# A change to a kernel

A Trainium2 kernel in raw Bass. Each change is traced through the code before it is run; then its result is given, and at the end why.

## The inputs

From the reference program:

~~~python
kernel_name = 'mk_xattn_ffn_d2_seqx_r4_788ec7'
~~~

The reference program's inputs, by name, type and shape:

~~~text
x: float32 [32, 128, 512]
ctx_2048: float32 [32, 128, 512]
L0_xattn_w: float32 [512]
L0_xattn_u: float32 [512]
L0_ffn_Wa: float32 [512, 1536]
L0_ffn_Wp: float32 [512, 512]
L0_ffn_w_std: float32 [16]
L0_ffn_w_rec: float32 [16]
L1_xattn_Wi: float32 [1536, 16]
L1_xattn_bi: float32 [16]
L1_xattn_Wf: float32 [1536, 16]
L1_xattn_bf: float32 [16]
L1_xattn_ln_scale: float32 [512]
L1_ffn_gate_w: float32 [512, 32]
L1_ffn_w_gate: float32 [32, 512, 192]
L1_ffn_w_up: float32 [32, 512, 192]
L1_ffn_w_down: float32 [32, 192, 512]
~~~

## The kernel

This version passes the check below. Parts that the changes do not touch are left out, as marked.

~~~python
from contextlib import ExitStack
import concourse.bass as bass
from concourse import mybir
F32 = mybir.dt.float32
BF16 = mybir.dt.bfloat16
F16 = mybir.dt.float16
U32 = mybir.dt.uint32
ALU = mybir.AluOpType
ACT = mybir.ActivationFunctionType
AX = mybir.AxisListType
P = 128
NEG = -1.0e30
K_SHIFT = 16.0
ROUND = 1.5 * 2.0 ** 23
U_CAP = 70.0
def build(nc, x, ctx_in, w, u, Wa, Wp, w_std, w_rec, Wi, bi, Wf, bf, ln_scale, gate_w, w_gate, w_up,
          w_down, out, NB=None, NE=None):
    B, T, D = x.shape
    H = w_std.shape[0]
    R = 8
    DH = D // H
    DS = DH - R
    KC = D // P
    E = gate_w.shape[1]
    INTER = w_gate.shape[2]
    I2 = INTER - P
    CAP = 2 * (B * T * 8 // E)
    assert T == P and H == 16 and DH == 32 and KC == 4 and E == 32 and INTER == 192
    nb, ne = NB or B, NE or E
    THRESH = 0.1
    QSCALE = float(DH) ** -0.5
    TOK = B * T
    GROUP = 2 * P
    SLOTS = E * CAP
    COLS = SLOTS // P
    WSC = 256.0
    acc_d = nc.dram_tensor("acc_scratch", [TOK + GROUP, D], F32, kind="Internal").ap()
    z_d = nc.dram_tensor("z_scratch", [TOK + GROUP, D], F32, kind="Internal").ap()
    slot_d = nc.dram_tensor("slot_scratch", [SLOTS + P, 2], U32, kind="Internal").ap()
    with ExitStack() as whole:
        def sem(name):
            return whole.enter_context(nc.semaphore(name))
        def sbw(name, shape, dt=F32):
            return whole.enter_context(nc.sbuf_tensor(name, shape, dt))
        ps = whole.enter_context(nc.psum_tensor("ps", [P, 8, 512], F32))
        counts = sbw("counts", [P, E], U32)
        with ExitStack() as ctx:
            def sb(name, shape, dt=F32):
                return ctx.enter_context(nc.sbuf_tensor(name, shape, dt))
# ... lines 50 to 113 left out
            on = sb("on", [P, D])
# ... lines 115 to 176 left out
            zero = sb("zero", [P, 2 * D])
# ... lines 178 to 184 left out
            act_step = sem("act_step")
            dve_step = sem("dve_step")
            pool_step = sem("pool_step")
# ... lines 188 to 259 left out
            scratch_set = sem("scratch_set")
# ... lines 261 to 279 left out
            def _(sp):
# ... lines 281 to 288 left out
                for k in range(KC):
                    for j, (c0, l0) in enumerate([(0, v_end), (q_end, ql_end)]):
                        sp.dma_start(wqk[:, k, j, :, 0:DS],
                                     wa_v[:, k, c0:c0 + H * DS].rearrange("p (h d) -> p h d", h=H)).then_inc(wa_loaded, 16)
                        sp.dma_start(wraw[:, (2 * k + j) * H * R:(2 * k + j + 1) * H * R],
                                     wa_v[:, k, l0:l0 + H * R]).then_inc(wa_loaded, 16)
                sp.dma_start(wv[:, :, :], wa_v[:, :, k_end:v_end]).then_inc(wa_loaded, 16)
                sp.dma_start(wp[:, :, :], Wp.rearrange("(k p) n -> p k n", p=P)).then_inc(wa_loaded, 16)
                sp.wait_ge(zeros_ready, 1)
                sp.sem_inc(zeros_ready, -1)
                for t_ in (acc_d, z_d):
                    sp.dma_start(t_[TOK:TOK + GROUP, :].rearrange("(p a) d -> p (a d)", p=P), zero[:, :])\
                      .then_inc(scratch_set, 16)
                sp.dma_start(slot_d[0:SLOTS, :].rearrange("(p s) c -> p (s c)", p=P), blank)\
                  .then_inc(scratch_set, 16)
                sp.wait_ge(masks_ready, 1)
                sp.sem_inc(masks_ready, -1)
                for a, (W_, c0) in enumerate([(Wi, 0), (Wf, 32)]):
                    v_ = W_.rearrange("(j k p) n -> p j k n", j=3, p=P)
                    for k in range(KC):
                        sp.dma_start(wg[:, 0, k, c0:c0 + H], v_[:, 0, k, :]).then_inc(wg_loaded, 16)
                        sp.dma_start(wg[:, 1, k, c0:c0 + H], v_[:, 1, k, :]).then_inc(wg_loaded, 16)
                        sp.dma_start(cm[:, a, 0, k * H:(k + 1) * H], v_[:, 2, k, :]).then_inc(wg_loaded, 16)
                sp.dma_start(gbias[0:H, :], bi.rearrange("(h a) -> h a", a=1)).then_inc(wg_loaded, 16)
                sp.dma_start(gbias[32:32 + H, :], bf.rearrange("(h a) -> h a", a=1)).then_inc(wg_loaded, 16)
                sp.dma_start(lnsc[:, :], ln_scale.partition_broadcast(P)).then_inc(wg_loaded, 16)
                sp.dma_start(gw[:, :, :], gate_w.rearrange("(k p) e -> p k e", p=P)).then_inc(wg_loaded, 16)
                def load_x(i):
                    sp.wait_ge(x_free, 1)
                    sp.sem_inc(x_free, -1)
                    sp.dma_start(xt[:, :], x[bass.ds(i, 1)].rearrange("a p d -> p (a d)")).then_inc(x_loaded, 16)
                def load_ctx(i):
                    sp.wait_ge(ct_free, 1)
                    sp.sem_inc(ct_free, -1)
                    sp.dma_start(ct[:, :], ctx_in[bass.ds(i, 1)].rearrange("a p d -> p (a d)")).then_inc(ctx_loaded, 16)
                def store(i):
                    sp.wait_ge(x3_go, 1)
                    sp.sem_inc(x3_go, -1)
                    sp.dma_start(acc_d[bass.ds(i * P, P), :], x3[:, :]).then_inc(x3_stored, 16)
                load_x(1)
                load_ctx(1)
# ... lines 330 to 343 left out
            def _(pool):
# ... lines 345 to 369 left out
                pool.affine_select(out=ind[:, :, :], in_=ind[:, :, :], compare_op=ALU.not_equal, fill=1.0, base=0,
                                   pattern=[[-1, 4], [-4, 4]], channel_multiplier=1).then_inc(pool_step, 1)
                pool.wait_ge(pool_step, 1)
                pool.sem_inc(pool_step, -1)
                pool.affine_select(out=bd[32:32 + H, :, :, :], in_=bd[32:32 + H, :, :, :],
                                   compare_op=ALU.not_equal, fill=1.0, base=0,
                                   pattern=[[-1, 4], [-4, 4], [0, T]], channel_multiplier=1).then_inc(pool_step, 1)
                pool.wait_ge(pool_step, 1)
                pool.sem_inc(pool_step, -1)
# ... lines 379 to 392 left out
                pool.iota(blank.bitcast(mybir.dt.int32).rearrange("p (a s c) -> p a s c", s=2, c=2)[:, :, :, 0],
                          pattern=[[0, COLS // 2], [P, 2]], base=TOK, channel_multiplier=1).then_inc(pool_step, 1)
                pool.wait_ge(pool_step, 1)
                pool.sem_inc(pool_step, -1)
# ... lines 397 to 407 left out
                def hold_ctx():
                    pool.wait_ge(ctx_used, 1)
                    pool.sem_inc(ctx_used, -1)
                    pool.tensor_copy(vTk[:, :, :], vT[:, :, :])
                    pool.tensor_copy(ctk[:, :], ct[:, :]).then_inc(pool_step, 1)
                    pool.wait_ge(pool_step, 1)
                    pool.sem_inc(pool_step, -1)
                    pool.sem_inc(ct_free, 1)
# ... lines 416 to 429 left out
                def second_residual():
# ... lines 431 to 436 left out
                    pool.sem_inc(x3_stored, -16)
                    pool.tensor_tensor(x3[:, :], x2[:, :], hw[:, :], ALU.add).then_inc(x3_ready, 1)
                def store_pairs():
                    pool.wait_ge(pairs_ready, 1)
                    pool.sem_inc(pairs_ready, -1)
                    for k in range(8):
                        pool.indirect_dma_start(out=slot_d[:, :], out_offset=bass.IndirectOffsetOnAxis(ap=slots[:, k:k + 1], axis=0),
                                                in_=pair[:, k, :], in_offset=None).then_inc(pairs_stored, 16)
                pool.wait_ge(tabs_ready, 1)
                pool.sem_inc(tabs_ready, -1)
                def pairs_done(n):
                    pool.wait_ge(pairs_stored, n * (16 * 8))
                    pool.sem_inc(pairs_free, 1)
                pool.wait_ge(scratch_set, 48)
                pool.sem_inc(scratch_set, -48)
                def step(ab, cd, pairs, ahead):
                    if ab:
                        hold_ctx()
                    if cd:
                        minus_running_max()
                    if ahead:
                        weigh_keys()
                    if pairs is not None:
                        store_pairs()
                    if ab:
                        spread_ctx()
                    if cd:
                        second_residual()
                    if pairs is not None:
                        pairs_done(pairs)
# ... lines 467 to 478 left out
            def _(act):
# ... lines 480 to 490 left out
                act.sem_inc(tab_parts, -1)
                act.activation(srl[:, 0:2, :], hs_[:, 0:2, :], ACT.Ln).then_inc(act_step, 1)
                act.wait_ge(act_step, 1)
                act.sem_inc(act_step, -1)
                act.activation(srl[:, 2:4, :], srl[:, 0:2, :], ACT.Exp, scale=0.5).then_inc(srs_ready, 1)
                def rstd_of(n, eps):
                    act.wait_ge((st0, st1, st2, st3)[n], 1)
                    act.sem_inc((st0, st1, st2, st3)[n], -1)
                    act.activation(lnv[n][:, :], mv[n][:, 1:2], ACT.Ln, bias=eps[:, :]).then_inc(act_step, 1)
                    act.wait_ge(act_step, 1)
                    act.sem_inc(act_step, -1)
                    act.activation(rstd[n][:, :], lnv[n][:, :], ACT.Exp, scale=-0.5).then_inc((rs0, rs1, rs2, rs3)[n], 1)
                def exp_k():
                    act.wait_ge(kT_ps, 1)
# ... lines 505 to 507 left out
                def vT_copy():
                    act.wait_ge(cT_ps, 1)
                    act.sem_inc(cT_ps, -1)
                    act.activation(vT[:, :, :].rearrange("p k t -> p (k t)"), ps[:, 0, :], ACT.Copy).then_inc(vT_ready, 1)
                def xnT_copy():
                    act.wait_ge(xnT_ps, 1)
                    act.sem_inc(xnT_ps, -1)
                    act.activation(xnT[:, :, :].rearrange("p k t -> p (k t)"), ps[:, 3, :], ACT.Copy).then_inc(xnT_ready, 1)
                def k_copy():
                    act.wait_ge(k_ps, 1)
                    act.sem_inc(k_ps, -1)
                    act.activation(ks[:, :, :].rearrange("p k t -> p (k t)"), ps[:, 1, :], ACT.Copy).then_inc(k_ready, 1)
                def v_copy():
                    act.wait_ge(v_ps, 1)
                    act.sem_inc(v_ps, -1)
                    act.activation(vs[:, :], ps[:, 2, :], ACT.Copy).then_inc(v_ready, 1)
                def exps(r):
                    act.wait_ge(nm_ready, 1)
# ... lines 526 to 537 left out
                def oT_copy():
                    act.wait_ge(oT_ps, 1)
                    act.sem_inc(oT_ps, -1)
                    act.activation(oT[:, :, :].rearrange("p k t -> p (k t)"), ps[:, 0, :], ACT.Copy).then_inc(oT_ready, 1)
                def qT_copy():
                    act.wait_ge(qT_ps, 1)
                    act.sem_inc(qT_ps, -1)
                    act.activation(qT[:, :, :].rearrange("p k t -> p (k t)"), ps[:, 4, :], ACT.Copy).then_inc(qT_ready, 1)
# ... lines 546 to 593 left out
                def step(ab, cd, before, ahead):
                    if cd:
                        rstd_of(2, eps5)
                        qT_copy()
                    if ab:
                        x1_copy()
                    if cd:
                        log_gates()
                    if ahead:
                        rstd_of(0, eps5)
                    if ab:
                        k_copy()
                    if ahead:
                        exp_k()
                        vT_copy()
                    if cd:
                        efm_part()
                        exp_log_d((0, 1))
                    if ab:
                        v_copy()
                    if cd:
                        exp_log_d((2, 3))
                    if ab:
                        exps(0)
                        exps(1)
                        exps(2)
                    if cd:
                        squares()
                    if ab:
                        pT_copy(1)
                    if cd:
                        head_rstd()
                    if ab:
                        exps(3)
                        pT_copy(3)
                    if ahead:
                        rstd_of(1, eps5)
                    if cd:
                        rstd_of(3, eps5)
                    if ahead:
                        xnT_copy()
                    if cd:
                        zT_copy(before)
                    if ab:
                        oT_copy()
                    if cd:
                        router_exp()
# ... lines 641 to 855 left out
            def _(dve):
# ... lines 857 to 907 left out
                def flat(t):
                    return t[:, :, :].rearrange("p k t -> p (k t)")
# ... lines 910 to 913 left out
                def key_norm():
                    norm(0, xt[:, :], kn[:, :], kn_ready)
# ... lines 916 to 1057 left out
                def wide(t, n):
                    return t[:, :].unsqueeze(2).to_broadcast([P, H, n])
# ... lines 1060 to 1176 left out
                def step(ab, cd, pairs, ahead):
                    if cd:
                        stats(2, x2[:, :])
                    if pairs:
                        take_places()
                    if cd:
                        norm(2, x2[:, :], qn[:, :], qn_ready)
                    if ab:
                        q_copy()
                    if ahead:
                        key_stats()
                    if pairs:
                        make_pairs()
                    if ahead:
                        key_norm()
                    if cd:
                        gate_sums()
                        decayed_scores((0, 1))
                    if ahead:
                        wkv_terms()
                        wkv_scans()
                    if cd:
                        decayed_scores((2, 3))
                    if ab:
                        row_max(0)
                        row_max(1)
                    if ahead:
                        wkv_ratio()
                    if cd:
                        normalize_heads()
                    if ab:
                        row_max(2)
                    if cd:
                        head_mean()
                    if ab:
                        pT_copy(0)
                        row_max(3)
                    if cd:
                        head_var()
                        head_norm()
                    if ab:
                        pT_copy(2)
                    if ahead:
                        first_residual()
                    if cd:
                        third_stats()
                    if ahead:
                        norm(1, x1n[:, :], xn[:, :], xn_ready)
                    if cd:
                        third_norm()
                    if ab:
                        divide_by_row_sums()
                    if cd:
                        router_max()
                        choose()
                    if ab:
                        add_attention()
                    if ahead:
                        dve.sem_inc(x1_go, 1)
# ... lines 1236 to 1251 left out
                dve.sem_inc(cnt_ps, -1)
                dve.tensor_scalar(cntf[:, :], ps[:, 7, 0:E], float(CAP), 1.0, ALU.min, ALU.max).then_inc(dve_step, 1)
                dve.wait_ge(dve_step, 1)
                dve.sem_inc(dve_step, -1)
# ... lines 1256 to 1261 left out
                dve.sem_inc(pairs_free, -1)
        with ExitStack() as ctx:
            def sb(name, shape, dt=F32):
                return ctx.enter_context(nc.sbuf_tensor(name, shape, dt))
            NGRP = CAP // GROUP
            USUAL = NGRP // 2 + 1
            ident = sb("ident2", [P, P])
            zero_i = sb("zero_i", [P, P])
            wst = sb("wst", [P, KC, 2 * INTER])
            wdst = sb("wdst", [P, 2, D])
            wh = sb("wh", [P, 2, KC, 2 * INTER], F16)
            wl = sb("wl", [P, 2, KC, 2 * INTER], F16)
            dh = sb("dh", [P, 2, 2, D], F16)
            dl = sb("dl", [P, 2, 2, D], F16)
            slot_t = sb("slot_t", [P, COLS, 2], U32)
            rare_rows = sb("rare_rows", [P, 2], U32)
            rows_now = sb("rows_now", [P, 2], U32)
            wts_now = sb("wts_now", [P, 2])
            m_add = sb("m_add", [P, 2], U32)
            xg = [sb(f"xg{b}", [P, 2, D]) for b in range(USUAL)]
            xh = sb("xh", [P, KC, GROUP], F16)
            xl = sb("xl", [P, KC, GROUP], F16)
            s1 = sb("s1", [P, GROUP])
            s2 = sb("s2", [I2, GROUP])
            h1 = sb("h1", [P, GROUP])
            h2 = sb("h2", [I2, GROUP])
            hh1 = sb("hh1", [P, GROUP], F16)
            hx2 = sb("hx2", [P, GROUP], F16)
            hl1 = sb("hl1", [P, GROUP], F16)
            y = sb("y", [P, 2, D])
            w_loaded = sem("w_loaded")
            w_staged = sem("w_staged")
            hi_ready = sem("hi_ready")
            hi_down_ready = sem("hi_down_ready")
            slots_loaded = sem("slots_loaded")
            wh_ready0 = sem("wh_ready0")
# ... lines 1298 to 1310 left out
            s_ready = sem("s_ready")
            hx2_ready = sem("hx2_ready")
            hh1_ready = sem("hh1_ready")
            hl1_ready = sem("hl1_ready")
            y_ps = sem("y_ps")
            wy_ready = [sem(f"wy_ready{h}") for h in range(2)]
            added = [sem(f"added{h}") for h in range(2)]
            copied = sem("copied")
            id_ready = sem("id_ready")
            slots_ready = sem("slots_ready")
            all_added = sem("all_added")
            wh_ready = (wh_ready0, wh_ready1)
            block2 = ctx.enter_context(nc.Block())
            def pairs_of_experts(eng, expert):
                with eng.Fori(0, ne // 2 - 1) as i:
                    for j in range(2):
                        expert(2 * i + j, j, True)
                for j in range(2):
                    expert(ne - 2 + j, j, j == 0)
            def count_of(eng, e):
                return eng.value_load(counts[0:1, bass.ds(e, 1)], min_val=1, max_val=CAP)
            def rolled_groups(eng, n, group):
                with eng.Fori(2, USUAL) as g:
                    with eng.If(n > g * GROUP):
                        group(g)
                with eng.If(n > USUAL * GROUP):
                    with eng.Fori(USUAL, NGRP) as g:
                        with eng.If(n > g * GROUP):
                            group(g)
            def written_out_groups(eng, n, group):
                for g in range(2, USUAL):
                    with eng.If(n > g * GROUP):
                        group(g, g)
                with eng.If(n > USUAL * GROUP):
                    with eng.Fori(USUAL, NGRP) as g:
                        with eng.If(n > g * GROUP):
                            group(g, 1)
            @block2.sync
            def _(sp):
                def load(e):
                    for src, c1_, c2_ in ((w_gate, 0, 2 * P), (w_up, P, 2 * P + I2)):
                        v_ = src[bass.ds(e, 1)].rearrange("a (k p) n -> p (a k) n", p=P)
                        sp.dma_start(wst[:, :, c1_:c1_ + P], v_[:, :, 0:P]).then_inc(w_loaded, 16)
                        sp.dma_start(wst[:, :, c2_:c2_ + I2], v_[:, :, P:INTER]).then_inc(w_loaded, 16)
                    v_ = w_down[bass.ds(e, 1)].rearrange("a i d -> (a i) d")
                    sp.dma_start(wdst[:, 0, :], v_[0:P, :]).then_inc(w_loaded, 16)
                    sp.dma_start(wdst[0:I2, 1, :], v_[P:INTER, :]).then_inc(w_loaded, 16)
                sp.dma_start(slot_t[:, :, :], slot_d[0:SLOTS, :].rearrange("(p s) c -> p s c", p=P)).then_inc(slots_loaded, 16)
                load(0)
                with sp.Fori(1, ne) as e:
                    sp.wait_ge(w_staged, 1)
                    sp.sem_inc(w_staged, -1)
                    load(e)
                sp.wait_ge(w_staged, 1)
                sp.sem_inc(w_staged, -1)
                sp.wait_ge(all_added, 1)
                sp.sem_inc(all_added, -1)
                sp.dma_start(out.rearrange("b t d -> (b t) d"), acc_d[0:TOK, :]).then_inc(copied, 16)
                sp.wait_ge(copied, 16)
            @block2.gpsimd
            def _(pool):
                def gather(b, rows):
                    pool.wait_ge(rows_free[b], 1)
                    pool.sem_inc(rows_free[b], -1)
                    for h in range(2):
                        pool.indirect_dma_start(out=xg[b][:, h, :], out_offset=None, in_=z_d[:, :],
                                                in_offset=bass.IndirectOffsetOnAxis(ap=rows(h), axis=0)).then_inc(landed[b], 16)
                def add_rows():
                    for h in range(2):
                        pool.wait_ge(wy_ready[h], 1)
                        pool.sem_inc(wy_ready[h], -1)
                        pool.indirect_dma_start(out=acc_d[:, :], out_offset=bass.IndirectOffsetOnAxis(ap=m_add[:, h:h + 1], axis=0),
                                                in_=y[:, h, :], in_offset=None, compute_op=ALU.add).then_inc(added[h], 16)
                def group(col, b):
                    gather(b, lambda h: slot_t[:, col + h, 0:1])
                    add_rows()
                def rare_group(col):
                    pool.tensor_copy(rare_rows[:, :], slot_t[:, bass.ds(col, 2), 0]).then_inc(pool_step, 1)
                    pool.wait_ge(pool_step, 1)
                    pool.sem_inc(pool_step, -1)
                    gather(1, lambda h: rare_rows[:, h:h + 1])
                    add_rows()
                def expert(e):
                    c0 = e * (CAP // P)
                    group(c0, 0)
                    group(c0 + 2, 1)
                    n = pool.value_load(counts[0:1, e:e + 1], min_val=1, max_val=CAP)
                    for g in range(2, USUAL):
                        with pool.If(n > g * GROUP):
                            group(c0 + 2 * g, g)
                    with pool.If(n > USUAL * GROUP):
                        with pool.Fori(USUAL, NGRP) as g:
                            with pool.If(n > g * GROUP):
                                rare_group(c0 + g * 2)
                pool.memset(zero_i[:, :], 0.0)
                for t_ in (hh1, hx2, hl1):
                    pool.memset(t_[:, :], 0.0)
                pool.memset(dh[:, 1, :, :], 0.0)
                pool.memset(dl[:, 1, :, :], 0.0)
                pool.memset(y[:, :, :], 0.0)
                pool.memset(wts_now[:, :], 0.0)
                for t_ in (m_add, rows_now):
                    pool.iota(t_[:, :].bitcast(mybir.dt.int32), pattern=[[P, 2]], base=TOK, channel_multiplier=1).then_inc(pool_step, 1)
                    pool.wait_ge(pool_step, 1)
                    pool.sem_inc(pool_step, -1)
                pool.affine_select(out=ident[:, :], in_=zero_i[:, :], compare_op=ALU.not_equal, fill=1.0, base=0,
                                   pattern=[[-1, P]], channel_multiplier=1).then_inc(pool_step, 1)
                pool.wait_ge(pool_step, 1)
                pool.sem_inc(pool_step, -1)
                pool.sem_inc(id_ready, 2)
                for b in range(USUAL):
                    pool.sem_inc(rows_free[b], 1)
                for h in range(2):
                    pool.sem_inc(wy_ready[h], 1)
                pool.wait_ge(slots_loaded, 16)
                pool.sem_inc(slots_loaded, -16)
                pool.sem_inc(slots_ready, 1)
                for e in range(ne):
                    expert(e)
                add_rows()
                add_rows()
            @block2.tensor
            def _(pe):
                n_landed = [pe.alloc_register(f"n_landed{b}") for b in range(USUAL)]
                for b in range(USUAL):
                    pe.reg_mov(n_landed[b], 0)
                def turn(b):
                    pe.reg_add(n_landed[b], n_landed[b], 32)
                    pe.wait_ge(landed[b], pe.snap(n_landed[b], min_val=32, max_val=32 * E * NGRP))
                    for bank, signal in ((0, rows_ps_act), (1, rows_ps_dve)):
                        for n in range(2):
# ... lines 1442 to 1446 left out
                def down(j, b=None):
                    pe.wait_ge(hx2_ready, 2)
                    pe.sem_inc(hx2_ready, -2)
                    for h in range(2):
                        o, t = ps[:, 5 + h, :], slice(h * P, h * P + P)
                        m = pe.matmul(o, hx2[:, t], dh[:, j, 1, :], start=True, stop=False)
                        if h == 0 and b is not None:
                            m.then_inc(rows_free[b], 1)
                        pe.matmul(o, hx2[0:I2, t], dl[0:I2, j, 1, :], start=False, stop=False)
                    pe.wait_ge(hh1_ready, 1)
                    pe.sem_inc(hh1_ready, -1)
                    for h in range(2):
                        o, t = ps[:, 5 + h, :], slice(h * P, h * P + P)
                        pe.matmul(o, hh1[:, t], dh[:, j, 0, :], start=False, stop=False)
                        pe.matmul(o, hh1[:, t], dl[:, j, 0, :], start=False, stop=False)
                    pe.wait_ge(hl1_ready, 1)
                    pe.sem_inc(hl1_ready, -1)
                    for h in range(2):
                        o, t = ps[:, 5 + h, :], slice(h * P, h * P + P)
                        pe.matmul(o, hl1[:, t], dh[:, j, 0, :], start=False, stop=True).then_inc(y_ps, 1)
                def gate_up(j):
                    def with_xh(c0, dst):
                        for k in range(KC):
                            pe.matmul(ps[:, dst, 0:GROUP], wh[:, j, k, c0:c0 + P], xh[:, k, :], start=(k == 0), stop=False)
                            pe.matmul(ps[:, dst, 0:GROUP], wl[:, j, k, c0:c0 + P], xh[:, k, :], start=False, stop=False)
                    def with_xl(c0, dst, signal):
                        for k in range(KC):
                            m = pe.matmul(ps[:, dst, 0:GROUP], wh[:, j, k, c0:c0 + P], xl[:, k, :], start=False,
# ... lines 1475 to 1487 left out
                    with_xl(P, 4, up_ps)
                def expert(e, j, more):
                    turn(0)
                    down(1 - j, 0)
                    pe.wait_ge(wh_ready[j], 1)
                    pe.sem_inc(wh_ready[j], -1)
                    gate_up(j)
                    def group(g, b):
                        turn(b)
                        down(j, b)
                        gate_up(j)
                    group(1, 1)
                    n = count_of(pe, e)
                    written_out_groups(pe, n, group)
# ... lines 1502 to 1504 left out
                pe.sem_inc(hh1_ready, 1)
                pe.sem_inc(hl1_ready, 1)
                pairs_of_experts(pe, expert)
                down(1)
            @block2.scalar
            def _(act):
                n_added = act.alloc_register("n_added")
                act.reg_mov(n_added, 0)
                def split_gate_up(j):
                    act.wait_ge(w_loaded, 96)
                    act.sem_inc(w_loaded, -96)
                    act.activation(wh[:, j, :, :], wst[:, :, :], ACT.Copy, scale=WSC).then_inc(hi_ready, 1)
                def split_down(j):
                    act.activation(dh[:, j, 0, :], wdst[:, 0, :], ACT.Copy, scale=WSC)
                    act.activation(dh[I2:2 * I2, j, 1, :], wdst[0:I2, 1, :], ACT.Copy, scale=WSC)
                    act.activation(dh[0:I2, j, 1, :], wdst[0:I2, 1, :], ACT.Copy, scale=WSC).then_inc(hi_down_ready, 1)
                def weigh():
                    act.reg_add(n_added, n_added, 16)
                    added_ = act.snap(n_added, min_val=16, max_val=16 * (E * NGRP + 2))
                    for h in range(2):
                        act.wait_ge(y_ps, 1)
                        act.sem_inc(y_ps, -1)
                        act.wait_ge(added[h], added_)
                        act.activation(m_add[:, h:h + 1], rows_now[:, h:h + 1], ACT.Copy)
                        act.activation(y[:, h, :], ps[:, 5 + h, :], ACT.Copy, scale=wts_now[:, h:h + 1]).then_inc((wy_ready[0], act_step)[h], 1)
                    act.wait_ge(act_step, 1)
                    act.sem_inc(act_step, -1)
                    act.sem_inc(wy_ready[1], 1)
                def note(col):
                    act.activation(rows_now[:, :], slot_t[:, bass.ds(col, 2), 0], ACT.Copy)
                    act.activation(wts_now[:, :], slot_t[:, bass.ds(col, 2), 1].bitcast(F32), ACT.Copy).then_inc(act_step, 1)
                    act.wait_ge(act_step, 1)
                    act.sem_inc(act_step, -1)
                def group(col, split=None):
                    act.wait_ge(rows_ps_act, 1)
                    act.sem_inc(rows_ps_act, -1)
                    act.activation(xh[:, 0:2, :], ps[:, 0, :].rearrange("p (k t) -> p k t", k=2), ACT.Copy).then_inc(xh_low_k, 1)
                    if split is not None:
                        split()
                    weigh()
                    note(col)
                    act.wait_ge(gate2_ps, 1)
                    act.sem_inc(gate2_ps, -1)
                    act.activation(s2[:, :], ps[0:I2, 3, 0:GROUP], ACT.Silu, scale=1.0 / WSC).then_inc(s2_ready, 1)
                    act.wait_ge(gate_ps, 1)
                    act.sem_inc(gate_ps, -1)
                    act.activation(s1[:, :], ps[:, 2, 0:GROUP], ACT.Silu, scale=1.0 / WSC).then_inc(s_ready, 1)
                def expert(e, j, more):
                    c0 = e * (CAP // P)
                    group(c0, (lambda: split_gate_up(1 - j)) if more else None)
                    group(c0 + 2, (lambda: split_down(1 - j)) if more else None)
                    n = count_of(act, e)
                    rolled_groups(act, n, lambda g: group(c0 + g * 2))
                act.preload_act_table_set("silu_and_others")
                split_gate_up(0)
                split_down(0)
                act.wait_ge(id_ready, 1)
                act.sem_inc(id_ready, -1)
                act.wait_ge(slots_ready, 1)
                act.sem_inc(slots_ready, -1)
                pairs_of_experts(act, expert)
                weigh()
                act.reg_add(n_added, n_added, 16)
                added_ = act.snap(n_added, min_val=16, max_val=16 * (E * NGRP + 2))
                for h in range(2):
                    act.wait_ge(added[h], added_)
                act.sem_inc(all_added, 1)
            @block2.vector
            def _(dve):
                def split_low(j):
                    dve.wait_ge(hi_ready, 1)
                    dve.sem_inc(hi_ready, -1)
                    dve.scalar_tensor_tensor(wl[:, j, :, :], wst[:, :, :], WSC, wh[:, j, :, :], ALU.mult, ALU.subtract)
                def split_low_down(j):
                    dve.wait_ge(hi_down_ready, 1)
                    dve.sem_inc(hi_down_ready, -1)
                    dve.scalar_tensor_tensor(dl[:, j, 0, :], wdst[:, 0, :], WSC, dh[:, j, 0, :], ALU.mult, ALU.subtract)
                    dve.scalar_tensor_tensor(dl[0:I2, j, 1, :], wdst[0:I2, 1, :], WSC, dh[0:I2, j, 1, :],
                                             ALU.mult, ALU.subtract).then_inc(dve_step, 1)
                    dve.wait_ge(dve_step, 1)
                    dve.sem_inc(dve_step, -1)
                    dve.sem_inc(wh_ready[j], 1)
                    dve.sem_inc(w_staged, 1)
                def gated(up, s, hi, hi_signal, full, low, low_signal):
                    dve.scalar_tensor_tensor(hi, up, 1.0 / WSC, s, ALU.mult, ALU.mult).then_inc(hi_signal, 1)
                    dve.scalar_tensor_tensor(full, up, 1.0 / WSC, s, ALU.mult, ALU.mult).then_inc(dve_step, 1)
                    dve.wait_ge(dve_step, 1)
                    dve.sem_inc(dve_step, -1)
                    dve.tensor_tensor(low, full, hi, ALU.subtract).then_inc(low_signal, 1)
                def group(split=None):
                    dve.wait_ge(rows_ps_dve, 1)
                    dve.sem_inc(rows_ps_dve, -1)
                    dve.tensor_copy(xh[:, 2:4, :], ps[:, 1, :].rearrange("p (k t) -> p k t", k=2)).then_inc(xh_high_k_pe, 1)
                    dve.wait_ge(xh_low_k, 1)
                    dve.sem_inc(xh_low_k, -1)
                    dve.sem_inc(xh_low_k_pe, 1)
                    dve.tensor_tensor(xl[:, 0:2, :], ps[:, 0, :].rearrange("p (k t) -> p k t", k=2), xh[:, 0:2, :],
                                      ALU.subtract).then_inc(dve_step, 1)
                    dve.wait_ge(dve_step, 1)
                    dve.sem_inc(dve_step, -1)
                    dve.tensor_tensor(xl[:, 2:4, :], ps[:, 1, :].rearrange("p (k t) -> p k t", k=2), xh[:, 2:4, :],
                                      ALU.subtract).then_inc(xl_ready, 1)
                    if split is not None:
                        split()
                    dve.wait_ge(s2_ready, 1)
                    dve.sem_inc(s2_ready, -1)
                    gated(ps[I2:2 * I2, 3, 0:GROUP], s2[:, :], hx2[0:I2, :], hx2_ready, h2[:, :], hx2[I2:2 * I2, :], hx2_ready)
                    dve.wait_ge(s_ready, 1)
                    dve.sem_inc(s_ready, -1)
                    dve.wait_ge(up_ps, 1)
                    dve.sem_inc(up_ps, -1)
                    gated(ps[:, 4, 0:GROUP], s1[:, :], hh1[:, :], hh1_ready, h1[:, :], hl1[:, :], hl1_ready)
                def expert(e, j, more):
                    group((lambda: split_low(1 - j)) if more else None)
                    group((lambda: split_low_down(1 - j)) if more else None)
                    n = count_of(dve, e)
                    rolled_groups(dve, n, lambda g: group())
                split_low(0)
                split_low_down(0)
                pairs_of_experts(dve, expert)
_INS = ['x', 'ctx_2048', 'L0_xattn_w', 'L0_xattn_u', 'L0_ffn_Wa', 'L0_ffn_Wp', 'L0_ffn_w_std', 'L0_ffn_w_rec',
        'L1_xattn_Wi', 'L1_xattn_bi', 'L1_xattn_Wf', 'L1_xattn_bf', 'L1_xattn_ln_scale', 'L1_ffn_gate_w',
        'L1_ffn_w_gate', 'L1_ffn_w_up', 'L1_ffn_w_down']
def kernel(**inputs):
# ... lines 1629 to 1634 left out
    for name in _INS:
        a = _np.ascontiguousarray(inputs[name])
        arrays[f"in_{name}_dram"] = a
        args.append(nc.dram_tensor(f"in_{name}_dram", a.shape, _mybir.dt.from_np(a.dtype), kind="ExternalInput").ap())
    out = nc.dram_tensor("out_0_dram", (32, 128, 512), _mybir.dt.float32, kind="ExternalOutput").ap()
# ... lines 1640 to 1643 left out
~~~

## The check

Each version is built for the chip and then run in the instruction-level simulator with its race detector on. The run must end, and the outputs must be finite and agree with the reference within bounds. A version can fail by a data race, a semaphore race, a deadlock, NaN or inf, wrong values, a read of memory that it has not written, or a refusal by the build. The simulator fills memory that was never written with NaN and refuses most reads of bytes that still belong to an earlier tile.

## Change 1, to the kernel above

~~~diff
--- before.py
+++ after.py
@@ -1265,19 +1265,19 @@
                 return ctx.enter_context(nc.sbuf_tensor(name, shape, dt))
             NGRP = CAP // GROUP
             USUAL = NGRP // 2 + 1
+            YBUF = 3
             ident = sb("ident2", [P, P])
             zero_i = sb("zero_i", [P, P])
-            wst = sb("wst", [P, KC, 2 * INTER])
+            wst = sb("wst", [P, KC, 2, INTER])
             wdst = sb("wdst", [P, 2, D])
             wh = sb("wh", [P, 2, KC, 2 * INTER], F16)
             wl = sb("wl", [P, 2, KC, 2 * INTER], F16)
             dh = sb("dh", [P, 2, 2, D], F16)
             dl = sb("dl", [P, 2, 2, D], F16)
             slot_t = sb("slot_t", [P, COLS, 2], U32)
-            rare_rows = sb("rare_rows", [P, 2], U32)
             rows_now = sb("rows_now", [P, 2], U32)
             wts_now = sb("wts_now", [P, 2])
-            m_add = sb("m_add", [P, 2], U32)
+            m_add = sb("m_add", [P, YBUF, 2], U32)
             xg = [sb(f"xg{b}", [P, 2, D]) for b in range(USUAL)]
             xh = sb("xh", [P, KC, GROUP], F16)
             xl = sb("xl", [P, KC, GROUP], F16)
@@ -1288,7 +1288,7 @@
             hh1 = sb("hh1", [P, GROUP], F16)
             hx2 = sb("hx2", [P, GROUP], F16)
             hl1 = sb("hl1", [P, GROUP], F16)
-            y = sb("y", [P, 2, D])
+            y = sb("y", [P, YBUF, 2, D])
             w_loaded = sem("w_loaded")
             w_staged = sem("w_staged")
             hi_ready = sem("hi_ready")
@@ -1314,13 +1314,16 @@
             hl1_ready = sem("hl1_ready")
             y_ps = sem("y_ps")
             wy_ready = [sem(f"wy_ready{h}") for h in range(2)]
-            added = [sem(f"added{h}") for h in range(2)]
+            added = [[sem(f"added{k}_{h}") for h in range(2)] for k in range(YBUF)]
             copied = sem("copied")
             id_ready = sem("id_ready")
             slots_ready = sem("slots_ready")
             all_added = sem("all_added")
             wh_ready = (wh_ready0, wh_ready1)
             block2 = ctx.enter_context(nc.Block())
+            PARTS = ((0, 2 * P, 0, P), (2 * P, 2 * INTER, P, INTER))
+            def in_parts(t, j, c0, c1):
+                return t[:, j, :, c0:c1].rearrange("p k (s n) -> p k s n", s=2)
             def pairs_of_experts(eng, expert):
                 with eng.Fori(0, ne // 2 - 1) as i:
                     for j in range(2):
@@ -1329,14 +1332,8 @@
                     expert(ne - 2 + j, j, j == 0)
             def count_of(eng, e):
                 return eng.value_load(counts[0:1, bass.ds(e, 1)], min_val=1, max_val=CAP)
-            def rolled_groups(eng, n, group):
-                with eng.Fori(2, USUAL) as g:
-                    with eng.If(n > g * GROUP):
-                        group(g)
-                with eng.If(n > USUAL * GROUP):
-                    with eng.Fori(USUAL, NGRP) as g:
-                        with eng.If(n > g * GROUP):
-                            group(g)
+            def y_buffer(g):
+                return YBUF - 1 if g == 0 else g % 2
             def written_out_groups(eng, n, group):
                 for g in range(2, USUAL):
                     with eng.If(n > g * GROUP):
@@ -1348,10 +1345,8 @@
             @block2.sync
             def _(sp):
                 def load(e):
-                    for src, c1_, c2_ in ((w_gate, 0, 2 * P), (w_up, P, 2 * P + I2)):
-                        v_ = src[bass.ds(e, 1)].rearrange("a (k p) n -> p (a k) n", p=P)
-                        sp.dma_start(wst[:, :, c1_:c1_ + P], v_[:, :, 0:P]).then_inc(w_loaded, 16)
-                        sp.dma_start(wst[:, :, c2_:c2_ + I2], v_[:, :, P:INTER]).then_inc(w_loaded, 16)
+                    for n, src in enumerate((w_gate, w_up)):
+                        sp.dma_start(wst[:, :, n, :], src[bass.ds(e, 1)].rearrange("a (k p) n -> p (a k) n", p=P)).then_inc(w_loaded, 16)
                     v_ = w_down[bass.ds(e, 1)].rearrange("a i d -> (a i) d")
                     sp.dma_start(wdst[:, 0, :], v_[0:P, :]).then_inc(w_loaded, 16)
                     sp.dma_start(wdst[0:I2, 1, :], v_[P:INTER, :]).then_inc(w_loaded, 16)
@@ -1375,42 +1370,60 @@
                     for h in range(2):
                         pool.indirect_dma_start(out=xg[b][:, h, :], out_offset=None, in_=z_d[:, :],
                                                 in_offset=bass.IndirectOffsetOnAxis(ap=rows(h), axis=0)).then_inc(landed[b], 16)
-                def add_rows():
+                n_added = [pool.alloc_register(f"n_scattered{k}") for k in range(YBUF)]
+                for k in range(YBUF):
+                    pool.reg_mov(n_added[k], 0)
+                def scatter(k, h):
+                    pool.indirect_dma_start(out=acc_d[:, :], out_offset=bass.IndirectOffsetOnAxis(ap=m_add[:, k, h:h + 1], axis=0),
+                                            in_=y[:, k, h, :], in_offset=None, compute_op=ALU.add).then_inc(added[k][h], 16)
+                def add_rows(k):
+                    pool.reg_add(n_added[k], n_added[k], 16)
                     for h in range(2):
                         pool.wait_ge(wy_ready[h], 1)
                         pool.sem_inc(wy_ready[h], -1)
-                        pool.indirect_dma_start(out=acc_d[:, :], out_offset=bass.IndirectOffsetOnAxis(ap=m_add[:, h:h + 1], axis=0),
-                                                in_=y[:, h, :], in_offset=None, compute_op=ALU.add).then_inc(added[h], 16)
-                def group(col, b):
+                        scatter(k, h)
+                def first_scatter(k):
+                    pool.reg_add(n_added[k], n_added[k], 16)
+                    for h in range(2):
+                        scatter(k, h)
+                def earlier_experts_added():
+                    n_ = [pool.snap(n_added[k], min_val=16, max_val=16 * (E * NGRP + 2)) for k in range(YBUF)]
+                    for k in range(YBUF):
+                        for h in range(2):
+                            pool.wait_ge(added[k][h], n_[k])
+                def gather_group(e, g, b):
+                    col = e * (CAP // P) + 2 * g
                     gather(b, lambda h: slot_t[:, col + h, 0:1])
-                    add_rows()
-                def rare_group(col):
-                    pool.tensor_copy(rare_rows[:, :], slot_t[:, bass.ds(col, 2), 0]).then_inc(pool_step, 1)
-                    pool.wait_ge(pool_step, 1)
-                    pool.sem_inc(pool_step, -1)
-                    gather(1, lambda h: rare_rows[:, h:h + 1])
-                    add_rows()
                 def expert(e):
-                    c0 = e * (CAP // P)
-                    group(c0, 0)
-                    group(c0 + 2, 1)
+                    gather_group(e, 1, 1)
+                    add_rows(y_buffer(0))
                     n = pool.value_load(counts[0:1, e:e + 1], min_val=1, max_val=CAP)
-                    for g in range(2, USUAL):
+                    with pool.If(n > 2 * GROUP):
+                        gather_group(e, 2, 2)
+                    if e + 1 < ne:
+                        gather_group(e + 1, 0, 0)
+                    earlier_experts_added()
+                    add_rows(y_buffer(1))
+                    for g in range(2, USUAL - 1):
                         with pool.If(n > g * GROUP):
-                            group(c0 + 2 * g, g)
-                    with pool.If(n > USUAL * GROUP):
-                        with pool.Fori(USUAL, NGRP) as g:
-                            with pool.If(n > g * GROUP):
-                                rare_group(c0 + g * 2)
+                            with pool.If(n > (g + 1) * GROUP):
+                                gather_group(e, g + 1, g + 1)
+                            add_rows(y_buffer(g))
+                    with pool.If(n > (USUAL - 1) * GROUP):
+                        add_rows(y_buffer(USUAL - 1))
+                    for g in range(USUAL, NGRP):
+                        with pool.If(n > g * GROUP):
+                            gather_group(e, g, 1)
+                            add_rows(y_buffer(g))
                 pool.memset(zero_i[:, :], 0.0)
                 for t_ in (hh1, hx2, hl1):
                     pool.memset(t_[:, :], 0.0)
                 pool.memset(dh[:, 1, :, :], 0.0)
                 pool.memset(dl[:, 1, :, :], 0.0)
-                pool.memset(y[:, :, :], 0.0)
+                pool.memset(y[:, :, :, :], 0.0)
                 pool.memset(wts_now[:, :], 0.0)
-                for t_ in (m_add, rows_now):
-                    pool.iota(t_[:, :].bitcast(mybir.dt.int32), pattern=[[P, 2]], base=TOK, channel_multiplier=1).then_inc(pool_step, 1)
+                for t_ in [m_add[:, k, :] for k in range(YBUF)] + [rows_now[:, :]]:
+                    pool.iota(t_.bitcast(mybir.dt.int32), pattern=[[P, 2]], base=TOK, channel_multiplier=1).then_inc(pool_step, 1)
                     pool.wait_ge(pool_step, 1)
                     pool.sem_inc(pool_step, -1)
                 pool.affine_select(out=ident[:, :], in_=zero_i[:, :], compare_op=ALU.not_equal, fill=1.0, base=0,
@@ -1420,15 +1433,16 @@
                 pool.sem_inc(id_ready, 2)
                 for b in range(USUAL):
                     pool.sem_inc(rows_free[b], 1)
-                for h in range(2):
-                    pool.sem_inc(wy_ready[h], 1)
+                first_scatter(y_buffer(0))
                 pool.wait_ge(slots_loaded, 16)
                 pool.sem_inc(slots_loaded, -16)
                 pool.sem_inc(slots_ready, 1)
+                gather_group(0, 0, 0)
+                first_scatter(1)
+                first_scatter(0)
                 for e in range(ne):
                     expert(e)
-                add_rows()
-                add_rows()
+                add_rows(y_buffer(0))
             @block2.tensor
             def _(pe):
                 n_landed = [pe.alloc_register(f"n_landed{b}") for b in range(USUAL)]
@@ -1508,25 +1522,32 @@
                 down(1)
             @block2.scalar
             def _(act):
-                n_added = act.alloc_register("n_added")
-                act.reg_mov(n_added, 0)
+                n_added = [act.alloc_register(f"n_added{k}") for k in range(YBUF)]
+                for k in range(YBUF):
+                    act.reg_mov(n_added[k], 0)
                 def split_gate_up(j):
-                    act.wait_ge(w_loaded, 96)
-                    act.sem_inc(w_loaded, -96)
-                    act.activation(wh[:, j, :, :], wst[:, :, :], ACT.Copy, scale=WSC).then_inc(hi_ready, 1)
+                    act.wait_ge(w_loaded, 64)
+                    act.sem_inc(w_loaded, -64)
+                    for c0, c1, n0, n1 in PARTS:
+                        a = act.activation(in_parts(wh, j, c0, c1), wst[:, :, :, n0:n1], ACT.Copy, scale=WSC)
+                    a.then_inc(hi_ready, 1)
                 def split_down(j):
                     act.activation(dh[:, j, 0, :], wdst[:, 0, :], ACT.Copy, scale=WSC)
                     act.activation(dh[I2:2 * I2, j, 1, :], wdst[0:I2, 1, :], ACT.Copy, scale=WSC)
                     act.activation(dh[0:I2, j, 1, :], wdst[0:I2, 1, :], ACT.Copy, scale=WSC).then_inc(hi_down_ready, 1)
-                def weigh():
-                    act.reg_add(n_added, n_added, 16)
-                    added_ = act.snap(n_added, min_val=16, max_val=16 * (E * NGRP + 2))
+                def all_scattered(k):
+                    act.reg_add(n_added[k], n_added[k], 16)
+                    n_ = act.snap(n_added[k], min_val=16, max_val=16 * (E * NGRP + 2))
+                    for h in range(2):
+                        act.wait_ge(added[k][h], n_)
+                def weigh(k):
+                    all_scattered(k)
+                    act.activation(m_add[:, k, :], rows_now[:, :], ACT.Copy)
                     for h in range(2):
                         act.wait_ge(y_ps, 1)
                         act.sem_inc(y_ps, -1)
-                        act.wait_ge(added[h], added_)
-                        act.activation(m_add[:, h:h + 1], rows_now[:, h:h + 1], ACT.Copy)
-                        act.activation(y[:, h, :], ps[:, 5 + h, :], ACT.Copy, scale=wts_now[:, h:h + 1]).then_inc((wy_ready[0], act_step)[h], 1)
+                        act.activation(y[:, k, h, :], ps[:, 5 + h, :], ACT.Copy, scale=wts_now[:, h:h + 1])\
+                           .then_inc((wy_ready[0], act_step)[h], 1)
                     act.wait_ge(act_step, 1)
                     act.sem_inc(act_step, -1)
                     act.sem_inc(wy_ready[1], 1)
@@ -1535,13 +1556,13 @@
                     act.activation(wts_now[:, :], slot_t[:, bass.ds(col, 2), 1].bitcast(F32), ACT.Copy).then_inc(act_step, 1)
                     act.wait_ge(act_step, 1)
                     act.sem_inc(act_step, -1)
-                def group(col, split=None):
+                def group(col, k, split=None):
                     act.wait_ge(rows_ps_act, 1)
                     act.sem_inc(rows_ps_act, -1)
                     act.activation(xh[:, 0:2, :], ps[:, 0, :].rearrange("p (k t) -> p k t", k=2), ACT.Copy).then_inc(xh_low_k, 1)
                     if split is not None:
                         split()
-                    weigh()
+                    weigh(k)
                     note(col)
                     act.wait_ge(gate2_ps, 1)
                     act.sem_inc(gate2_ps, -1)
@@ -1551,10 +1572,13 @@
                     act.activation(s1[:, :], ps[:, 2, 0:GROUP], ACT.Silu, scale=1.0 / WSC).then_inc(s_ready, 1)
                 def expert(e, j, more):
                     c0 = e * (CAP // P)
-                    group(c0, (lambda: split_gate_up(1 - j)) if more else None)
-                    group(c0 + 2, (lambda: split_down(1 - j)) if more else None)
+                    group(c0, y_buffer(0), (lambda: split_gate_up(1 - j)) if more else None)
+                    group(c0 + 2, y_buffer(1), (lambda: split_down(1 - j)) if more else None)
                     n = count_of(act, e)
-                    rolled_groups(act, n, lambda g: group(c0 + g * 2))
+                    with act.Fori(1, NGRP // 2) as two:
+                        for g in range(2):
+                            with act.If(n > two * (2 * GROUP) + g * GROUP):
+                                group(c0 + two * 4 + 2 * g, y_buffer(2 + g))
                 act.preload_act_table_set("silu_and_others")
                 split_gate_up(0)
                 split_down(0)
@@ -1563,18 +1587,18 @@
                 act.wait_ge(slots_ready, 1)
                 act.sem_inc(slots_ready, -1)
                 pairs_of_experts(act, expert)
-                weigh()
-                act.reg_add(n_added, n_added, 16)
-                added_ = act.snap(n_added, min_val=16, max_val=16 * (E * NGRP + 2))
-                for h in range(2):
-                    act.wait_ge(added[h], added_)
+                weigh(y_buffer(0))
+                for k in range(YBUF):
+                    all_scattered(k)
                 act.sem_inc(all_added, 1)
             @block2.vector
             def _(dve):
                 def split_low(j):
                     dve.wait_ge(hi_ready, 1)
                     dve.sem_inc(hi_ready, -1)
-                    dve.scalar_tensor_tensor(wl[:, j, :, :], wst[:, :, :], WSC, wh[:, j, :, :], ALU.mult, ALU.subtract)
+                    for c0, c1, n0, n1 in PARTS:
+                        dve.scalar_tensor_tensor(in_parts(wl, j, c0, c1), wst[:, :, :, n0:n1], WSC, in_parts(wh, j, c0, c1),
+                                                 ALU.mult, ALU.subtract)
                 def split_low_down(j):
                     dve.wait_ge(hi_down_ready, 1)
                     dve.sem_inc(hi_down_ready, -1)
@@ -1618,7 +1642,7 @@
                     group((lambda: split_low(1 - j)) if more else None)
                     group((lambda: split_low_down(1 - j)) if more else None)
                     n = count_of(dve, e)
-                    rolled_groups(dve, n, lambda g: group())
+                    written_out_groups(dve, n, lambda g, b: group())
                 split_low(0)
                 split_low_down(0)
                 pairs_of_experts(dve, expert)
~~~

### Trace

1. The diff in order.
   - YBUF = 3. `wst` becomes [P, KC, 2, INTER] and `rare_rows` goes. `m_add` and `y` gain a buffer axis, and `added` becomes 3 x 2 semaphores.
   - PARTS and `in_parts` are new. `rolled_groups` goes and `y_buffer` comes.
   - SP `load` issues four DMAs instead of six.
   - Pool gets issued-count registers, `scatter`, `first_scatter`, `earlier_experts_added`, gathers issued ahead, and rare groups written out.
   - Pool's initialisation covers all buffers. Three first scatters replace the `wy_ready` presets, and one tail `add_rows` remains.
   - ACT `split_gate_up` runs in two parts, `weigh(k)` uses per-buffer counts, the group loop goes by pairs, and the tail changes.
   - DVE `split_low` runs in two parts and the group loop becomes `written_out_groups`.

2. Constants: TOK = 4096, CAP = 2*(4096*8/32) = 2048, GROUP = 256, NGRP = 8, USUAL = 5, CAP//P = 16, COLS = 512. `y_buffer` gives 2,1,0,1,0,1,0,1 for groups 0 to 7. The growth is 8 KiB for `y` and 16 bytes for `m_add`. The visible second-phase tensors total about 80 KiB, far below the limit.

3. Does the weight layout keep its column meaning? Part one is (0,256,0,128): s=0 puts gate 0:128 in `wh` columns 0:128, and s=1 puts up 0:128 in 128:256. Part two is (256,384,128,192): gate 128:192 goes to 256:320 and up 128:192 to 320:384. The old loads used offsets 0, P, 2P and 2P+I2, so the columns are the same. Each part has shape [128,4,2,n] on both sides. The k and s steps of `wst` are 384 and 192 and can merge; s and n of `wh` are contiguous. The operands are SBUF, start at partition 0, and have at most three free dims. They are legal and do not start in different quadrants.

4. Load count: two DMAs for gate/up and two for down give 64, matching `act.wait_ge(w_loaded, 64)` and -64. The next load follows `w_staged`, which comes after the `dve_step` wait in `split_low_down`. DVE is strict FIFO, so both low parts have read `wst` by then. ACT signals `hi_ready` on its second part only; its FIFO covers the first. The four down/gate loads share one semaphore but only the total is awaited. This closes.

5. Does ACT run the same groups? `Fori(1, 4)` gives two = 1,2,3. At two=1, g=0 the condition is n > 512, column c0+4, buffer 0. At two=1, g=1: n > 768, c0+6, buffer 1. At two=3, g=1: n > 1792, c0+14, buffer 1. The greatest slice is 496+14 to 512, in bounds. PE and DVE run groups 2,3,4 and then 5 to 7 under the same thresholds. Since n > 1280 guards exactly what group 5 needs, the counts agree for every n.

6. Buffer pairing between Pool and ACT: each ACT group calls `weigh(y_buffer(g))`, carrying the previous group's result. Pool does `add_rows(y_buffer(0))`, then 1, then in `range(2, 4)` buffers 0 and 1, then group 4 with buffer 0, then 5,6,7 with 1,0,1. The tail uses buffer 2 on both sides. The order matches throughout.

7. Completion counts: `first_scatter(k)` brings added[k][h] to 16. ACT's first `weigh(k)` raises its register to 16 and waits 16; Pool then issues the next, for 32. The second weigh waits 32. At the end each `all_scattered(k)` adds 16 once more, so it waits for every scatter of that buffer, including one that was never weighed. Can two DMAs fill one semaphore together? Scatter (k,h) is issued only after a `weigh(k)` that waited for the preceding (k,h), so one is in flight per semaphore.

8. Contents of the buffers: the Pool memset covers all of `y`, and the iotas write m_add[:,0..2,:] and `rows_now` with TOK+p and TOK+128+p, each iota waited. Thus the first scatters read written bytes. Later `m_add[:, k, :]` is overwritten only after both added[k][h]. `wy_ready[0]` rides on the first `y` activation, behind the index copy in ACT's FIFO; `wy_ready[1]` comes after `act_step`. `note` rewrites `rows_now` after that wait. Nothing stale is read.

9. Could the gathers ahead deadlock? Pool takes b0 for expert 0 before the loop, then b1, then waits for `weigh(2)`. That needs `y_ps` from `down(1-j, 0)`, which for expert 0 needs, of the gathers, only landed[0]. It also signals rows_free[0], so `gather_group(1, 0, 0)` goes on. Group 2's rows are requested before add_rows(1), group 3's before group 2's add, group 4's before group 3's. Group 5 waits rows_free[1], signalled by group 1's down; group 6 by group 5's down. Every wait has an earlier signal. For e = 31 the next-expert gather is skipped. PE's landed[b] counts rise 32 per use, with one pair outstanding per b.

10. Can accumulates of different experts lose additions? Buffer 2 in expert e carries the last group of e-1, whose real rows are disjoint from that expert's other groups. Then `earlier_experts_added()` waits for all issued counts on all six semaphores before add_rows(1), which carries group 0 of e. Expert e therefore starts adding only after every add through e-1 landed. Groups within e name different tokens, as far as the visible slot scheme shows; `places` and `make_pairs` are partly left out. Real rows close here.

11. What of rows 4096 to 4351? The three first scatters name the same rows for each h with no wait between them, and expert 0's add_rows(2) names them again having awaited only buffer 2's. An expert with fewer than 256 tokens also pads both group 0 and group 1. The Trainium skill's DMA page says nothing holds the destination of an accumulating DMA between its read and write, so this is a real unordered overlap. The first additions are of zero, and the output copy takes only acc_d[0:TOK], so values cannot suffer. Gathers read `z_d`, not `acc_d`.

12. Would the detector report it? The version before waited added[0] alone before issuing the next h=0 scatter, while the preceding h=1 scatter had no such wait. At an expert boundary those two can name one real token, and both declare acc_d[:, :]. That version passes, which suggests such same-queue accumulates are not reported; it is evidence, not proof for the fully overlapping first scatters.

13. Registers and semaphores: Pool gains three registers and 96 snaps of them; semaphores grow by four. Totals depend on hidden lines and on the builder, and no printed line shows an excess.

14. Weighing up: layout, counts, buffer turns and gather credits close. The riskiest new access is the accumulate across experts, closed for real rows by `pool.wait_ge(added[k][h], n_[k])`. The remaining risk is a race report on the dummy rows. A pass is the forecast.

Verdict before the run: it passes the check (chance of passing: 78 in 100).

### Result

The version failed with a data race.

~~~text
RaceCondition: Single-core race (core 0)
READ(acc_scratch) without proper synchronization with prior op WRITE(acc_scratch) that updates added2_0 to 16, but this READ only waited on added2_0 >= 0. Both are SDMA packets (numbered per (queue, engine) ring, over the whole run, in the order their producers registered them): prior is packet #256 on SWDGE queue 0 (qPoolDynamic) engine 0; current is packet #260 on SWDGE queue 0 (qPoolDynamic) engine 0: same ring (engine 0), but no packet from #256 up to (not including) #260 carries DMB, and a bit on the later packet itself orders nothing before it. Remedy: DMB on the earlier packet (or one b [cut]
Prior Instruction I-3198 :  PL DMACopy out=[dt.float32@acc_scratch_set:[[512, 4352], [1, 512]]] in=[dt.float32@y_set+2048:[[3072, 128], [1, 512]], dt.uint32@m_add_set+4:[[6, 128], [1, 1]], R[Pool_last_index_3196]] queue=qPoolDynamic mode=Copy oob_is_err=True cce_op=AluOpType.add single_packet=False ant_dge_precooked=False  update:S[added2_0]+=16
Current Instruction I-3216 :  PL DMACopy out=[dt.float32@acc_scratch_set:[[512, 4352], [1, 512]]] in=[dt.float32@y_set+1024:[[3072, 128], [1, 512]], dt.uint32@m_add_set+2:[[6, 128], [1, 1]], R[Pool_last_index_3214]] queue=qPoolDynamic mode=Copy oob_is_err=True cce_op=AluOpType.add single_packet=False ant_dge_precooked=False  update:S[added1_0]+=16
~~~

## Trying a fix

Step 11 found it: `first_scatter(y_buffer(0))` (I-3198, `added2_0`) and `first_scatter(1)` (I-3216, `added1_0`) accumulate into the same spare rows, unwaited. The message is cut inside its remedy. Completion waits are needed there, and on buffer 1 for that step's padded groups 0 and 1.

~~~diff
--- before.py
+++ after.py
@@ -1387,9 +1387,11 @@
                     for h in range(2):
                         scatter(k, h)
-                def earlier_experts_added():
-                    n_ = [pool.snap(n_added[k], min_val=16, max_val=16 * (E * NGRP + 2)) for k in range(YBUF)]
-                    for k in range(YBUF):
+                    for h in range(2):
+                        pool.wait_ge(added[k][h], 16)
+                def scatters_added(ks):
+                    n_ = [pool.snap(n_added[k], min_val=16, max_val=16 * (E * NGRP + 2)) for k in ks]
+                    for k, n_k in zip(ks, n_):
                         for h in range(2):
-                            pool.wait_ge(added[k][h], n_[k])
+                            pool.wait_ge(added[k][h], n_k)
                 def gather_group(e, g, b):
                     col = e * (CAP // P) + 2 * g
@@ -1397,4 +1399,5 @@
                 def expert(e):
                     gather_group(e, 1, 1)
+                    scatters_added((1,))
                     add_rows(y_buffer(0))
                     n = pool.value_load(counts[0:1, e:e + 1], min_val=1, max_val=CAP)
@@ -1403,5 +1406,5 @@
                     if e + 1 < ne:
                         gather_group(e + 1, 0, 0)
-                    earlier_experts_added()
+                    scatters_added(range(YBUF))
                     add_rows(y_buffer(1))
                     for g in range(2, USUAL - 1):
~~~

Each first scatter now lands before the next buffer's is issued, and expert 0's first `add_rows` follows all of them in Pool order. The buffer 1 wait covers a padded group 0 before its group 1. Each new wait names only scatters already issued, so no cycle arises. The risks are 32 more snapped registers and a later race that the startup race hid; both weigh less than the closed overlap. Chance of passing: 77 in 100.

The patched version passed the check.

The run confirms the waits in `first_scatter`; it was not made on a chip. "covers a padded group 0 before its group 1" is false for expert 31: its group 1 goes through the tail `add_rows(y_buffer(0))`, which no buffer 1 wait precedes. That is the other place to mend. Elsewhere `scatters_added((1,))` runs whatever the count, giving up the overlap with buffer 1's last scatter; no run tested that hunk alone.

## Why change 1 failed

The rule comes from the message: an accumulate reads its destination, so it must be ordered after the completion of an earlier write to the same bytes (here by a wait), or, within one ring, by a barrier, and sharing a ring does not order a read after that write. Before the change, each scatter of a half after its first followed `act.wait_ge(added[h], added_)`, and the two halves start on disjoint rows. Here only zeros are added to zeroed dummy rows and the output copies `acc_d[0:TOK]`, so the result would be unharmed (not run on a chip).

The trace in hindsight. Step 11 found the exact overlap: the first scatters "name the same rows for each h with no wait between them". Step 12 then discounted it: "which suggests such same-queue accumulates are not reported". That assumed that the earlier version's h=1 and next h=0 scatters overlapped in the actual run, which was never established. Harmless values do not answer a check that lists data races separately; three unwaited accumulates over `base=TOK` rows occur on every run. Step 14 then took the accumulate across experts for "The riskiest new access", where the first scatters were.

Step 11 also named padding shared by groups 0 and 1 when an expert has fewer than 256 tokens. The patched version orders those scatters for every expert but the last. That reading supposes that slots fill from group 0 upward, which the left-out lines decide. Eight pairs for each of 4096 tokens make 1024 per expert on average, so the test probably never meets the case.

To carry over. When accumulating scatters get several buffers, check that any two scatters, priming and padded ones included, name disjoint destination rows, or that the later is ordered after the earlier one's completion. Zeros and unread dummy rows do not excuse them from a race check.
